# A change to a kernel

A Trainium2 kernel in raw Bass. Each change is traced through the code before it is run; then its result is given, and at the end why.

## The inputs

From the reference program:

~~~python
kernel_name = 'mk_dlrm_tower_d1_rec_r8_e07e4a'
~~~

The reference program's inputs, by name, type and shape:

~~~text
dense_ctx: float32 [512, 16]
ids: int32 [512, 27]
tbl_0: float32 [1250, 128]
tbl_1: float32 [12500, 128]
tbl_2: float32 [1250, 128]
tbl_3: float32 [1250, 128]
tbl_4: float32 [1000, 128]
tbl_5: float32 [1000, 128]
tbl_6: float32 [1000, 128]
tbl_7: float32 [12500, 128]
tbl_8: float32 [12500, 128]
tbl_9: float32 [125000, 128]
tbl_10: float32 [1000, 128]
tbl_11: float32 [1250, 128]
tbl_12: float32 [12500, 128]
tbl_13: float32 [12500, 128]
tbl_14: float32 [1000, 128]
tbl_15: float32 [1250, 128]
tbl_16: float32 [12500, 128]
tbl_17: float32 [1250, 128]
tbl_18: float32 [1000, 128]
tbl_19: float32 [1250, 128]
tbl_20: float32 [12500, 128]
tbl_21: float32 [12500, 128]
tbl_22: float32 [1000, 128]
tbl_23: float32 [1000, 128]
tbl_24: float32 [1000, 128]
tbl_25: float32 [1250, 128]
tbl_26: float32 [1250, 128]
W_top1: float32 [367, 512]
b_top1: float32 [512]
W_top2: float32 [512, 256]
b_top2: float32 [256]
W_top3: float32 [256, 1]
~~~

## The kernel

This version passes the check below.

~~~python
import numpy as np
import concourse.bass as bass
from concourse import mybir
from contextlib import ExitStack
B = 512
F = 27
D = 128
ND = 16
H1, H2 = 512, 256
P = 128
T = B // P
SLOT = 32
GS = P // SLOT
GROUPS = P // GS
UNIT = 8
UNITS = GROUPS // UNIT
Q = P // SLOT
K1 = 7
BANK = 512
ROWS_OH = 1000
CH = 8
CR = ROWS_OH // CH
ONEHOT = [4, 5, 6, 10, 14, 18]
X = len(ONEHOT)
NT = 4
GATHERED = [f for f in range(F) if f not in ONEHOT]
NGF = len(GATHERED)
ORDER = ONEHOT + GATHERED
TG = [(a, min(a + 4, NGF)) for a in range(0, NGF, 4)]
NTG = len(TG)
MC = H1 // P
MC2 = H2 // P
def tower(nc, ids, ids_t, dense_t, tbls, w1, w2, cols, y):
    fp32 = mybir.dt.float32
    i32 = mybir.dt.int32
    ALU = mybir.AluOpType
    ACT = mybir.ActivationFunctionType
    with ExitStack() as ctx:
        def sb(name, shape, dt=fp32):
            return ctx.enter_context(nc.sbuf_tensor(name, shape, dt))
        def pb(name, shape):
            return ctx.enter_context(nc.psum_tensor(name, shape, fp32))
        def sem(name):
            return ctx.enter_context(nc.semaphore(name))
        ids_sb = sb("ids_sb", [P, T, F], i32)
        ids_bc = sb("ids_bc", [CR, X, B], i32)
        tbl_sb = sb("tbl_sb", [CR, NT, CH * D])
        onehot = sb("onehot", [CR, 2, CH, B])
        row_i = sb("row_i", [P, CH], i32)
        row_no = sb("row_no", [P, CH])
        emb = sb("emb", [P, T, NGF, D])
        embT = sb("embT", [P, T, P, SLOT])
        ident = sb("ident", [P, P])
        dots = sb("dots", [P, T, K1, P])
        w1_sb = sb("w1_sb", [P, K1, H1])
        w2_sb = sb("w2_sb", [P, MC, H2])
        cols_sb = sb("cols_sb", [P, MC + 2 * MC2])
        b1_sb = cols_sb[:, 0:MC]
        b2_sb = cols_sb[:, MC:MC + MC2]
        w3_sb = cols_sb[:, MC + MC2:MC + 2 * MC2]
        h1 = sb("h1", [P, MC, P])
        h2 = sb("h2", [P, MC2, P])
        y_sb = sb("y_sb", [1, B])
        tp = pb("tp", [P, 2, BANK])
        gram = [pb(f"gram{i}", [P, 2, BANK]) for i in range(2)]
        half = [pb(f"half{i}", [P, 4, P]) for i in range(2)]
        s_ids = sem("s_ids")
        s_idsbc = sem("s_idsbc")
        s_tbl = [sem(f"s_tbl{n}") for n in range(X)]
        s_w1 = sem("s_w1")
        s_wr = sem("s_wr")
        s_dense = sem("s_dense")
        s_rowi = sem("s_rowi")
        s_row = sem("s_row")
        s_id0 = sem("s_id0")
        s_ident = sem("s_ident")
        s_zero = sem("s_zero")
        s_oh = sem("s_oh")
        s_gat = [[sem(f"s_gat{t}_{g}") for g in range(NTG)] for t in range(T)]
        s_tp = sem("s_tp")
        s_tpfree = sem("s_tpfree")
        s_embA = sem("s_embA")
        s_gram = sem("s_gram")
        s_dotsa = sem("s_dotsa")
        s_dotsv = sem("s_dotsv")
        s_ps1 = sem("s_ps1")
        s_h1a = sem("s_h1a")
        s_h1v = sem("s_h1v")
        s_ps2 = sem("s_ps2")
        s_h2a = sem("s_h2a")
        s_h2v = sem("s_h2v")
        s_ps3 = sem("s_ps3")
        s_y = sem("s_y")
        s_out = sem("s_out")
        block = ctx.enter_context(nc.Block())
        fills = []
        for n in range(X):
            fills.append(("oh", n))
            if n == 2:
                fills += [("tp", 0, g) for g in range(NTG)]
        for t in range(1, T):
            fills += [("tp", t, g) for g in range(NTG)]
        fill_no = {w: i for i, w in enumerate(fills)}
        @block.sync
        def _(sp):
            sp.dma_start(ids_sb[:], ids.rearrange("(t p) f -> p t f", p=P)).then_inc(s_ids, 16)
            for n, f in enumerate(ONEHOT):
                sp.dma_start(ids_bc[:, n, :], ids_t[f:f + 1, :].broadcast_to([CR, B])).then_inc(s_idsbc, 16)
            for n, f in enumerate(ONEHOT):
                if n >= NT:
                    sp.wait_ge(s_tp, fill_no[("oh", n - NT)] + 1)
                sp.dma_start(tbl_sb[:, n % NT, :], tbls[f].rearrange("(p c) d -> p (c d)", c=CH)).then_inc(s_tbl[n], 16)
            sp.wait_ge(s_y, T)
            sp.dma_start(y, y_sb[:, :]).then_inc(s_out, 16)
            sp.wait_ge(s_out, 16)
        @block.gpsimd
        def _(pool):
            nc.gpsimd.iota(row_i[:], pattern=[[1, CH]], base=0, channel_multiplier=CH).then_inc(s_rowi, 1)
            nc.gpsimd.memset(ident[:], 0.0).then_inc(s_id0, 1)
            pool.wait_ge(s_id0, 1)
            nc.gpsimd.affine_select(out=ident[:], in_=ident[:], compare_op=ALU.not_equal, fill=1.0, base=0,
                                    pattern=[[-1, P]], channel_multiplier=1).then_inc(s_ident, 1)
            pool.wait_ge(s_ids, 16)
            for t in range(T):
                for g, (a, e) in enumerate(TG):
                    for n in range(a, e):
                        f = GATHERED[n]
                        nc.gpsimd.indirect_dma_start(
                            out=emb[:, t, n, :], out_offset=None, in_=tbls[f],
                            in_offset=bass.IndirectOffsetOnAxis(ap=ids_sb[:, t, f:f + 1], axis=0),
                        ).then_inc(s_gat[t][g], 16)
        def evac_fill(eng, copy, what):
            i = fill_no[what]
            eng.wait_ge(s_tp, i + 1)
            if what[0] == "oh":
                n = what[1]
                copy(embT[:, :, :, n].rearrange("p t b -> p (t b)"), tp[:, i % 2, :]).then_inc(s_tpfree if i % 2 == 0 else s_embA, 1)
            else:
                _, t, g = what
                a, e = TG[g]
                copy(embT[:, t, :, X + a:X + e],
                     tp[:, i % 2, 0:(e - a) * P].rearrange("p (f b) -> p b f", f=e - a)).then_inc(
                         s_tpfree if i % 2 == 0 else s_embA, 1)
        def evac_unit(eng, copy, t, u, samples, final):
            i = t * UNITS + u
            eng.wait_ge(s_gram, i + 1)
            for s in samples:
                for q in range(Q):
                    nk = min(K1, F - 1 - K1 * q)
                    src = gram[i % 2][SLOT * s:SLOT * s + F, :, 0:4 * GS * F].rearrange(
                        "p h (g s j) -> p h g s j", g=4, s=GS)[:, :, :, s, K1 * q:K1 * q + nk]
                    dst = dots[SLOT * q:SLOT * q + F, t, 0:nk, :].rearrange(
                        "p k (u h g s) -> p u h g s k", u=UNITS, h=2, g=4)[:, u, :, :, s, :]
                    last = copy(dst, src)
            last.then_inc(final, 1)
        @block.vector
        def _(dve):
            nc.vector.memset(dots[:], 0.0).then_inc(s_zero, 1)
            nc.vector.memset(embT[:, :, :, F:SLOT].rearrange("p t b s -> p (t b) s"), 0.0).then_inc(s_zero, 1)
            dve.wait_ge(s_rowi, 1)
            nc.vector.tensor_copy(row_no[:], row_i[:]).then_inc(s_row, 1)
            dve.wait_ge(s_row, 1)
            dve.wait_ge(s_zero, 2)
            dve.wait_ge(s_idsbc, 16 * X)
            def make_onehot(n):
                if n >= 2:
                    dve.wait_ge(s_tp, fill_no[("oh", n - 2)] + 1)
                for c in range(CH):
                    nc.vector.tensor_scalar(onehot[:, n % 2, c, :], ids_bc[:, n, :], row_no[0:CR, c:c + 1], None,
                                            ALU.is_equal).then_inc(s_oh, 1)
            made = 0
            for i, what in enumerate(fills):
                if what[0] == "oh":
                    while made < min(X, what[1] + 2):
                        make_onehot(made)
                        made += 1
                elif what[1] > 0:
                    break
                if i % 2 == 0:
                    evac_fill(dve, nc.vector.tensor_copy, what)
            for t in range(T):
                if t > 0:
                    for g in range(NTG):
                        if fill_no[("tp", t, g)] % 2 == 0:
                            evac_fill(dve, nc.vector.tensor_copy, ("tp", t, g))
                for u in range(UNITS):
                    evac_unit(dve, nc.vector.tensor_copy, t, u, (2, 3), s_dotsv)
                dve.wait_ge(s_ps1, t * 2 + 2)
                for m in (2, 3):
                    nc.vector.tensor_scalar(h1[:, m, :], half[1][:, m - 2, :], b1_sb[:, m:m + 1], 0.0, ALU.add,
                                            ALU.max).then_inc(s_h1v, 1)
                dve.wait_ge(s_ps2, t * MC2 + 2)
                nc.vector.tensor_scalar(h2[:, 1, :], half[1][:, 2, :], b2_sb[:, 1:2], 0.0, ALU.add,
                                        ALU.max).then_inc(s_h2v, 1)
                dve.wait_ge(s_ps3, t + 1)
                nc.vector.tensor_copy(y_sb[:, t * P:(t + 1) * P], half[0][0:1, 3, :]).then_inc(s_y, 1)
        @block.scalar
        def _(act):
            act.dma_start(w1_sb[:], w1).then_inc(s_w1, 16)
            act.dma_start(w2_sb[:], w2.rearrange("(c p) n -> p c n", p=P)).then_inc(s_wr, 16)
            act.dma_start(cols_sb[:], cols).then_inc(s_wr, 16)
            act.wait_ge(s_zero, 2)
            act.dma_start(dots[3 * SLOT:3 * SLOT + ND, :, K1 - 1, :],
                          dense_t.rearrange("n (t b) -> n t b", t=T)).then_inc(s_dense, 16)
            for i, what in enumerate(fills):
                if what[0] == "tp" and what[1] > 0:
                    break
                if i % 2 == 1:
                    evac_fill(act, nc.scalar.copy, what)
            act.wait_ge(s_wr, 32)
            for t in range(T):
                if t > 0:
                    for g in range(NTG):
                        if fill_no[("tp", t, g)] % 2 == 1:
                            evac_fill(act, nc.scalar.copy, ("tp", t, g))
                for u in range(UNITS):
                    evac_unit(act, nc.scalar.copy, t, u, (0, 1), s_dotsa)
                act.wait_ge(s_ps1, t * 2 + 1)
                for m in (0, 1):
                    nc.scalar.activation(h1[:, m, :], half[0][:, m, :], ACT.Relu, bias=b1_sb[:, m:m + 1]).then_inc(s_h1a, 1)
                act.wait_ge(s_ps2, t * MC2 + 1)
                nc.scalar.activation(h2[:, 0, :], half[0][:, 2, :], ACT.Relu, bias=b2_sb[:, 0:1]).then_inc(s_h2a, 1)
        @block.tensor
        def _(pe):
            def tp_free(i):
                if i >= 2:
                    pe.wait_ge(s_tpfree if i % 2 == 0 else s_embA, i // 2)
            def one_hot(n):
                i = fill_no[("oh", n)]
                tp_free(i)
                pe.wait_ge(s_tbl[n], 16)
                for c in range(CH):
                    pe.wait_ge(s_oh, n * CH + c + 1)
                    last = nc.tensor.matmul(tp[:, i % 2, :], tbl_sb[:, n % NT, c * D:(c + 1) * D], onehot[:, n % 2, c, :],
                                            start=(c == 0), stop=(c == CH - 1))
                last.then_inc(s_tp, 1)
            def transposes(t, g):
                i = fill_no[("tp", t, g)]
                tp_free(i)
                a, e = TG[g]
                pe.wait_ge(s_gat[t][g], 16 * (e - a))
                for n in range(a, e):
                    last = nc.tensor.transpose(tp[:, i % 2, (n - a) * P:(n - a + 1) * P], emb[:, t, n, :], ident[:])
                last.then_inc(s_tp, 1)
            pe.wait_ge(s_ident, 1)
            for what in fills:
                if what[0] == "oh":
                    one_hot(what[1])
                elif what[1] == 0:
                    transposes(0, what[2])
            for t in range(T):
                if t > 0:
                    for g in range(NTG):
                        transposes(t, g)
                n_even = (fill_no[("tp", t, NTG - 1)] + 2) // 2
                n_odd = (fill_no[("tp", t, NTG - 1)] + 1) // 2
                if t == 0:
                    n_even = (fill_no[("oh", X - 1)] + 2) // 2
                    n_odd = (fill_no[("oh", X - 1)] + 1) // 2
                    pe.wait_ge(s_zero, 2)
                pe.wait_ge(s_tpfree, n_even)
                pe.wait_ge(s_embA, n_odd)
                for u in range(UNITS):
                    i = t * UNITS + u
                    if i >= 2:
                        pe.wait_ge(s_dotsa, i - 1)
                        pe.wait_ge(s_dotsv, i - 1)
                    for g in range(UNIT):
                        b0 = (u * UNIT + g) * GS
                        last = nc.tensor.matmul(gram[i % 2][:, g // 4, (g % 4) * GS * F:(g % 4 + 1) * GS * F],
                                                embT[:, t, b0:b0 + GS, :].rearrange("p b s -> p (b s)"),
                                                embT[:, t, b0:b0 + GS, 0:F],
                                                start=True, stop=True)
                    last.then_inc(s_gram, 1)
                if t == 0:
                    pe.wait_ge(s_w1, 16)
                    pe.wait_ge(s_wr, 32)
                    pe.wait_ge(s_dense, 16)
                pe.wait_ge(s_dotsa, UNITS * (t + 1))
                pe.wait_ge(s_dotsv, UNITS * (t + 1))
                if t > 0:
                    pe.wait_ge(s_y, t)
                for m in range(MC):
                    for k in range(K1):
                        last = nc.tensor.matmul(half[m // 2][:, m % 2, :], w1_sb[:, k, m * P:(m + 1) * P], dots[:, t, k, :],
                                                start=(k == 0), stop=(k == K1 - 1))
                    if m % 2 == 1:
                        last.then_inc(s_ps1, 1)
                for m2 in range(MC2):
                    for m in range(MC):
                        pe.wait_ge(s_h1a if m < 2 else s_h1v, 2 * t + 2)
                        last = nc.tensor.matmul(half[m2][:, 2, :], w2_sb[:, m, m2 * P:(m2 + 1) * P],
                                                h1[:, m, :], start=(m == 0), stop=(m == MC - 1))
                    last.then_inc(s_ps2, 1)
                for m2 in range(MC2):
                    pe.wait_ge(s_h2a if m2 == 0 else s_h2v, t + 1)
                    last = nc.tensor.matmul(half[0][0:1, 3, :], w3_sb[:, m2:m2 + 1], h2[:, m2, :],
                                            start=(m2 == 0), stop=(m2 == MC2 - 1))
                last.then_inc(s_ps3, 1)
def kernel(**inputs):
    import concourse.bacc as bacc
    from concourse.bass_utils import run_bass_kernel_spmd as run
    nc = bacc.Bacc("TRN2", target_bir_lowering=False, num_devices=1)
    arrays = {}
    def give(name, a):
        a = np.ascontiguousarray(a)
        arrays[name] = a
        return nc.dram_tensor(name, a.shape, mybir.dt.from_np(a.dtype), kind="ExternalInput").ap()
    w_top1 = np.asarray(inputs["W_top1"])
    w1 = np.zeros((P, K1, H1), w_top1.dtype)
    for j in range(F - 1):
        for i in range(j + 1, F):
            hi, lo = max(ORDER[i], ORDER[j]), min(ORDER[i], ORDER[j])
            w1[SLOT * (j // K1) + i, j % K1] = w_top1[hi * (hi - 1) // 2 + lo]
    w1[3 * SLOT:3 * SLOT + ND, K1 - 1] = w_top1[F * (F - 1) // 2:]
    ids = give("ids_dram", inputs["ids"])
    ids_t = give("ids_t_dram", np.asarray(inputs["ids"]).T)
    dense_t = give("dense_t_dram", np.asarray(inputs["dense_ctx"]).T)
    tbls = [give(f"tbl_{f}_dram", inputs[f"tbl_{f}"]) for f in range(F)]
    w1 = give("w1_dram", w1)
    w2 = give("w2_dram", inputs["W_top2"])
    columns = [np.asarray(inputs[n]).reshape(-1, P) for n in ("b_top1", "b_top2", "W_top3")]
    cols = give("cols_dram", np.concatenate(columns).T)
    y = nc.dram_tensor("y_dram", (B, 1), mybir.dt.float32, kind="ExternalOutput").ap()
    tower(nc, ids, ids_t, dense_t, tbls, w1, w2, cols, y.rearrange("b o -> o b"))
    r = run(nc, [arrays], core_ids=[0])
    return r.results[0]["y_dram"]
~~~

## The check

Each version is built for the chip and then run in the instruction-level simulator with its race detector on. The run must end, and the outputs must be finite and agree with the reference within bounds. A version can fail by a data race, a semaphore race, a deadlock, NaN or inf, wrong values, a read of memory that it has not written, or a refusal by the build. The simulator fills memory that was never written with NaN and refuses most reads of bytes that still belong to an earlier tile.

## Change 1, to the kernel above

~~~diff
--- before.py
+++ after.py
@@ -14,9 +14,13 @@
 GROUPS = P // GS
 UNIT = 8
 UNITS = GROUPS // UNIT
+US = UNIT * GS
 Q = P // SLOT
-K1 = 7
 BANK = 512
+HALF = (F - 1) // 2
+MERGED = HALF + 1
+K1 = -(-MERGED // Q)
+DENSE_Q, DENSE_K = Q - 1, MERGED - K1 * (Q - 1)
 ROWS_OH = 1000
 CH = 8
 CR = ROWS_OH // CH
@@ -24,17 +28,29 @@
 X = len(ONEHOT)
 NT = 4
 GATHERED = [f for f in range(F) if f not in ONEHOT]
-NGF = len(GATHERED)
+NG = len(GATHERED)
 ORDER = ONEHOT + GATHERED
-TG = [(a, min(a + 4, NGF)) for a in range(0, NGF, 4)]
+TRANS = 4
+TG = [(a, min(a + TRANS, NG)) for a in range(0, NG, TRANS)]
 NTG = len(TG)
 MC = H1 // P
 MC2 = H2 // P
-def tower(nc, ids, ids_t, dense_t, tbls, w1, w2, cols, y):
-    fp32 = mybir.dt.float32
-    i32 = mybir.dt.int32
+def fill_order():
+    early = [("tr", t, g) for t in (0, 1) for g in range(NTG)]
+    order = []
+    for n in range(X):
+        order.append(("oh", n))
+        if n >= 2:
+            order += early[:3]
+            early = early[3:]
+    return order + early + [("tr", t, g) for t in range(2, T) for g in range(NTG)]
+def tower(nc, ids, ids_t, dense_t, tbls, w1, w2, cols, pick, y):
+    fp32, bf16, i32, u16 = (mybir.dt.float32, mybir.dt.bfloat16, mybir.dt.int32, mybir.dt.uint16)
     ALU = mybir.AluOpType
     ACT = mybir.ActivationFunctionType
+    FILLS = fill_order()
+    FILL_NO = {w: i for i, w in enumerate(FILLS)}
+    EARLY = [w for w in FILLS if w[0] == "oh" or w[1] < 2]
     with ExitStack() as ctx:
         def sb(name, shape, dt=fp32):
             return ctx.enter_context(nc.sbuf_tensor(name, shape, dt))
@@ -44,83 +60,89 @@
             return ctx.enter_context(nc.semaphore(name))
         ids_sb = sb("ids_sb", [P, T, F], i32)
         ids_bc = sb("ids_bc", [CR, X, B], i32)
-        tbl_sb = sb("tbl_sb", [CR, NT, CH * D])
+        table = sb("table", [CR, NT, CH * D])
         onehot = sb("onehot", [CR, 2, CH, B])
-        row_i = sb("row_i", [P, CH], i32)
+        row_int = sb("row_int", [P, CH], i32)
         row_no = sb("row_no", [P, CH])
-        emb = sb("emb", [P, T, NGF, D])
+        emb = sb("emb", [P, T, NG, D])
         embT = sb("embT", [P, T, P, SLOT])
-        ident = sb("ident", [P, P])
-        dots = sb("dots", [P, T, K1, P])
+        ident = sb("ident", [P, P], bf16)
+        dots = sb("dots", [P, T, 2, K1, P])
+        pick_sb = sb("pick_sb", [P, K1], i32)
         w1_sb = sb("w1_sb", [P, K1, H1])
         w2_sb = sb("w2_sb", [P, MC, H2])
         cols_sb = sb("cols_sb", [P, MC + 2 * MC2])
         b1_sb = cols_sb[:, 0:MC]
         b2_sb = cols_sb[:, MC:MC + MC2]
         w3_sb = cols_sb[:, MC + MC2:MC + 2 * MC2]
-        h1 = sb("h1", [P, MC, P])
-        h2 = sb("h2", [P, MC2, P])
+        h1 = sb("h1", [P, MC, 2 * P])
+        h2 = sb("h2", [P, MC2, 2 * P])
         y_sb = sb("y_sb", [1, B])
-        tp = pb("tp", [P, 2, BANK])
-        gram = [pb(f"gram{i}", [P, 2, BANK]) for i in range(2)]
-        half = [pb(f"half{i}", [P, 4, P]) for i in range(2)]
-        s_ids = sem("s_ids")
-        s_idsbc = sem("s_idsbc")
-        s_tbl = [sem(f"s_tbl{n}") for n in range(X)]
-        s_w1 = sem("s_w1")
-        s_wr = sem("s_wr")
-        s_dense = sem("s_dense")
-        s_rowi = sem("s_rowi")
-        s_row = sem("s_row")
-        s_id0 = sem("s_id0")
-        s_ident = sem("s_ident")
-        s_zero = sem("s_zero")
-        s_oh = sem("s_oh")
-        s_gat = [[sem(f"s_gat{t}_{g}") for g in range(NTG)] for t in range(T)]
-        s_tp = sem("s_tp")
-        s_tpfree = sem("s_tpfree")
-        s_embA = sem("s_embA")
-        s_gram = sem("s_gram")
-        s_dotsa = sem("s_dotsa")
-        s_dotsv = sem("s_dotsv")
-        s_ps1 = sem("s_ps1")
-        s_h1a = sem("s_h1a")
-        s_h1v = sem("s_h1v")
-        s_ps2 = sem("s_ps2")
-        s_h2a = sem("s_h2a")
-        s_h2v = sem("s_h2v")
-        s_ps3 = sem("s_ps3")
-        s_y = sem("s_y")
-        s_out = sem("s_out")
+        fill = pb("fill", [P, 2, BANK])
+        gram = [pb(f"gram{i}", [P, UNIT, P]) for i in range(2)]
+        layer = [pb(f"layer{i}", [P, BANK]) for i in range(2)]
+        emb_h = emb[:].bitcast(bf16).rearrange("p t n (d h) -> p t n h d", h=2)
+        fill_h = fill[:].bitcast(bf16).rearrange("p i (n h b) -> p i n h b", h=2, b=P)
+        fill_u = fill[:].bitcast(u16).rearrange("p i (n h b) -> p i b n h", h=2, b=P)
+        embT_u = embT[:].bitcast(u16).rearrange("p t b (s h) -> p t b s h", h=2)
+        ids_in = sem("ids_in")
+        idsbc_in = [sem(f"idsbc_in{n}") for n in range(X)]
+        table_in = [sem(f"table_in{n}") for n in range(X)]
+        w1_in = sem("w1_in")
+        rest_in = sem("rest_in")
+        dense_in = sem("dense_in")
+        gathered = [[sem(f"gathered{t}_{g}") for g in range(NTG)] for t in range(T)]
+        row_made = sem("row_made")
+        row_ready = sem("row_ready")
+        ident_zero = sem("ident_zero")
+        ident_ready = sem("ident_ready")
+        zeros_ready = sem("zeros_ready")
+        onehot_ready = sem("onehot_ready")
+        filled = sem("filled")
+        taken_v = sem("taken_v")
+        taken_a = sem("taken_a")
+        gram_ready = sem("gram_ready")
+        dots_a = sem("dots_a")
+        dots_v = sem("dots_v")
+        merged = sem("merged")
+        layer1_ready = sem("layer1_ready")
+        h1_a = sem("h1_a")
+        h1_v = sem("h1_v")
+        layer2_ready = sem("layer2_ready")
+        h2_a = sem("h2_a")
+        h2_v = sem("h2_v")
+        layer3_ready = sem("layer3_ready")
+        y_ready = sem("y_ready")
+        y_out = sem("y_out")
         block = ctx.enter_context(nc.Block())
-        fills = []
-        for n in range(X):
-            fills.append(("oh", n))
-            if n == 2:
-                fills += [("tp", 0, g) for g in range(NTG)]
-        for t in range(1, T):
-            fills += [("tp", t, g) for g in range(NTG)]
-        fill_no = {w: i for i, w in enumerate(fills)}
         @block.sync
         def _(sp):
-            sp.dma_start(ids_sb[:], ids.rearrange("(t p) f -> p t f", p=P)).then_inc(s_ids, 16)
+            sp.dma_start(ids_sb[:], ids.rearrange("(t p) f -> p t f", p=P)).then_inc(ids_in, 16)
             for n, f in enumerate(ONEHOT):
-                sp.dma_start(ids_bc[:, n, :], ids_t[f:f + 1, :].broadcast_to([CR, B])).then_inc(s_idsbc, 16)
-            for n, f in enumerate(ONEHOT):
+                if n == NT:
+                    sp.dma_start(w1_sb[:], w1).then_inc(w1_in, 16)
                 if n >= NT:
-                    sp.wait_ge(s_tp, fill_no[("oh", n - NT)] + 1)
-                sp.dma_start(tbl_sb[:, n % NT, :], tbls[f].rearrange("(p c) d -> p (c d)", c=CH)).then_inc(s_tbl[n], 16)
-            sp.wait_ge(s_y, T)
-            sp.dma_start(y, y_sb[:, :]).then_inc(s_out, 16)
-            sp.wait_ge(s_out, 16)
+                    sp.wait_ge(filled, FILL_NO[("oh", n - NT)] + 1)
+                sp.dma_start(ids_bc[:, n, :], ids_t[f:f + 1, :].broadcast_to([CR, B])).then_inc(idsbc_in[n], 16)
+                sp.dma_start(table[:, n % NT, :], tbls[f].rearrange("(p c) d -> p (c d)", c=CH)).then_inc(
+                    table_in[n], 16)
+            sp.dma_start(w2_sb[:], w2.rearrange("(c p) n -> p c n", p=P)).then_inc(rest_in, 16)
+            sp.dma_start(cols_sb[:], cols).then_inc(rest_in, 16)
+            sp.dma_start(pick_sb[:], pick).then_inc(rest_in, 16)
+            sp.wait_ge(zeros_ready, 2)
+            sp.dma_start(dots[DENSE_Q * SLOT:DENSE_Q * SLOT + ND, :, 0, DENSE_K, :],
+                         dense_t.rearrange("n (t b) -> n t b", t=T)).then_inc(dense_in, 16)
+            sp.wait_ge(y_ready, 3)
+            sp.dma_start(y, y_sb[:, :]).then_inc(y_out, 16)
+            sp.wait_ge(y_out, 16)
         @block.gpsimd
         def _(pool):
-            nc.gpsimd.iota(row_i[:], pattern=[[1, CH]], base=0, channel_multiplier=CH).then_inc(s_rowi, 1)
-            nc.gpsimd.memset(ident[:], 0.0).then_inc(s_id0, 1)
-            pool.wait_ge(s_id0, 1)
+            nc.gpsimd.iota(row_int[:], pattern=[[1, CH]], base=0, channel_multiplier=CH).then_inc(row_made, 1)
+            nc.gpsimd.memset(ident[:], 0.0).then_inc(ident_zero, 1)
+            pool.wait_ge(ident_zero, 1)
             nc.gpsimd.affine_select(out=ident[:], in_=ident[:], compare_op=ALU.not_equal, fill=1.0, base=0,
-                                    pattern=[[-1, P]], channel_multiplier=1).then_inc(s_ident, 1)
-            pool.wait_ge(s_ids, 16)
+                                    pattern=[[-1, P]], channel_multiplier=1).then_inc(ident_ready, 1)
+            pool.wait_ge(ids_in, 16)
             for t in range(T):
                 for g, (a, e) in enumerate(TG):
                     for n in range(a, e):
@@ -128,175 +150,188 @@
                         nc.gpsimd.indirect_dma_start(
                             out=emb[:, t, n, :], out_offset=None, in_=tbls[f],
                             in_offset=bass.IndirectOffsetOnAxis(ap=ids_sb[:, t, f:f + 1], axis=0),
-                        ).then_inc(s_gat[t][g], 16)
-        def evac_fill(eng, copy, what):
-            i = fill_no[what]
-            eng.wait_ge(s_tp, i + 1)
+                        ).then_inc(gathered[t][g], 16)
+        def take_fill(eng, copy, taken, what):
+            i = FILL_NO[what]
+            eng.wait_ge(filled, i + 1)
             if what[0] == "oh":
-                n = what[1]
-                copy(embT[:, :, :, n].rearrange("p t b -> p (t b)"), tp[:, i % 2, :]).then_inc(s_tpfree if i % 2 == 0 else s_embA, 1)
+                copy(embT[:, :, :, what[1]].rearrange("p t b -> p (t b)"), fill[:, i % 2, :]).then_inc(taken, 1)
             else:
                 _, t, g = what
                 a, e = TG[g]
-                copy(embT[:, t, :, X + a:X + e],
-                     tp[:, i % 2, 0:(e - a) * P].rearrange("p (f b) -> p b f", f=e - a)).then_inc(
-                         s_tpfree if i % 2 == 0 else s_embA, 1)
-        def evac_unit(eng, copy, t, u, samples, final):
+                copy(embT_u[:, t, :, X + a:X + e, :], fill_u[:, i % 2, :, 0:e - a, :]).then_inc(taken, 1)
+        def take_unit(eng, copy, taken, t, u, samples):
             i = t * UNITS + u
-            eng.wait_ge(s_gram, i + 1)
+            eng.wait_ge(gram_ready, i + 1)
             for s in samples:
                 for q in range(Q):
-                    nk = min(K1, F - 1 - K1 * q)
-                    src = gram[i % 2][SLOT * s:SLOT * s + F, :, 0:4 * GS * F].rearrange(
-                        "p h (g s j) -> p h g s j", g=4, s=GS)[:, :, :, s, K1 * q:K1 * q + nk]
-                    dst = dots[SLOT * q:SLOT * q + F, t, 0:nk, :].rearrange(
-                        "p k (u h g s) -> p u h g s k", u=UNITS, h=2, g=4)[:, u, :, :, s, :]
+                    nk = min(K1, MERGED - K1 * q)
+                    c = SLOT * s + K1 * q
+                    one = gram[i % 2][SLOT * s:SLOT * (s + 1), :, c:c + nk]
+                    src = bass.AP(tensor=one.tensor, offset=one.offset, ap=[one.ap[0], one.ap[1], [HALF, 2], one.ap[2]])
+                    dst = dots[SLOT * q:SLOT * (q + 1), t, :, 0:nk, u * US:(u + 1) * US].rearrange(
+                        "p h k (g s) -> p s g h k", s=GS)[:, s]
                     last = copy(dst, src)
-            last.then_inc(final, 1)
+            last.then_inc(taken, 1)
         @block.vector
         def _(dve):
-            nc.vector.memset(dots[:], 0.0).then_inc(s_zero, 1)
-            nc.vector.memset(embT[:, :, :, F:SLOT].rearrange("p t b s -> p (t b) s"), 0.0).then_inc(s_zero, 1)
-            dve.wait_ge(s_rowi, 1)
-            nc.vector.tensor_copy(row_no[:], row_i[:]).then_inc(s_row, 1)
-            dve.wait_ge(s_row, 1)
-            dve.wait_ge(s_zero, 2)
-            dve.wait_ge(s_idsbc, 16 * X)
             def make_onehot(n):
+                dve.wait_ge(idsbc_in[n], 16)
                 if n >= 2:
-                    dve.wait_ge(s_tp, fill_no[("oh", n - 2)] + 1)
+                    dve.wait_ge(filled, FILL_NO[("oh", n - 2)] + 1)
                 for c in range(CH):
                     nc.vector.tensor_scalar(onehot[:, n % 2, c, :], ids_bc[:, n, :], row_no[0:CR, c:c + 1], None,
-                                            ALU.is_equal).then_inc(s_oh, 1)
-            made = 0
-            for i, what in enumerate(fills):
-                if what[0] == "oh":
-                    while made < min(X, what[1] + 2):
-                        make_onehot(made)
-                        made += 1
-                elif what[1] > 0:
-                    break
+                                            ALU.is_equal).then_inc(onehot_ready, 1)
+            def take_tile(t):
+                for u in range(UNITS):
+                    i = t * UNITS + u
+                    take_unit(dve, nc.vector.tensor_copy, dots_v, t, u, (2, 3))
+                    dve.wait_ge(dots_v, i + 1)
+                    dve.wait_ge(dots_a, i + 1)
+                    b = slice(u * US, (u + 1) * US)
+                    nc.vector.copy_predicated(dots[:, t, 0, :, b], pick_sb[:].unsqueeze(2).broadcast_to([P, K1, US]),
+                                              dots[:, t, 1, :, b]).then_inc(merged, 1)
+            def layers(r, t0, t1):
+                n = (t1 - t0) * P
+                dve.wait_ge(layer1_ready, 2 * r + 2)
+                for m in (2, 3):
+                    nc.vector.tensor_scalar(h1[:, m, 0:n], layer[1][:, (m - 2) * n:(m - 1) * n], b1_sb[:, m:m + 1],
+                                            0.0, ALU.add, ALU.max).then_inc(h1_v, 1)
+                dve.wait_ge(layer2_ready, 2 * r + 2)
+                nc.vector.tensor_scalar(h2[:, 1, 0:n], layer[1][:, 0:n], b2_sb[:, 1:2], 0.0, ALU.add,
+                                        ALU.max).then_inc(h2_v, 1)
+                dve.wait_ge(layer3_ready, r + 1)
+                nc.vector.tensor_copy(y_sb[:, t0 * P:t1 * P], layer[0][0:1, 2 * P:2 * P + n]).then_inc(y_ready, 1)
+            dve.wait_ge(row_made, 1)
+            nc.vector.tensor_copy(row_no[:], row_int[:]).then_inc(row_ready, 1)
+            dve.wait_ge(row_ready, 1)
+            make_onehot(0)
+            make_onehot(1)
+            nc.vector.memset(embT[:, :, :, F:SLOT].rearrange("p t b s -> p (t b) s"), 0.0).then_inc(zeros_ready, 1)
+            nc.vector.memset(dots[DENSE_Q * SLOT:P, :, :, DENSE_K:K1, :].rearrange("p t h k b -> p (t h) (k b)"),
+                             0.0).then_inc(zeros_ready, 1)
+            for i, what in enumerate(EARLY):
                 if i % 2 == 0:
-                    evac_fill(dve, nc.vector.tensor_copy, what)
-            for t in range(T):
-                if t > 0:
-                    for g in range(NTG):
-                        if fill_no[("tp", t, g)] % 2 == 0:
-                            evac_fill(dve, nc.vector.tensor_copy, ("tp", t, g))
-                for u in range(UNITS):
-                    evac_unit(dve, nc.vector.tensor_copy, t, u, (2, 3), s_dotsv)
-                dve.wait_ge(s_ps1, t * 2 + 2)
-                for m in (2, 3):
-                    nc.vector.tensor_scalar(h1[:, m, :], half[1][:, m - 2, :], b1_sb[:, m:m + 1], 0.0, ALU.add,
-                                            ALU.max).then_inc(s_h1v, 1)
-                dve.wait_ge(s_ps2, t * MC2 + 2)
-                nc.vector.tensor_scalar(h2[:, 1, :], half[1][:, 2, :], b2_sb[:, 1:2], 0.0, ALU.add,
-                                        ALU.max).then_inc(s_h2v, 1)
-                dve.wait_ge(s_ps3, t + 1)
-                nc.vector.tensor_copy(y_sb[:, t * P:(t + 1) * P], half[0][0:1, 3, :]).then_inc(s_y, 1)
+                    take_fill(dve, nc.vector.tensor_copy, taken_v, what)
+                if what[0] == "oh" and what[1] + 2 < X:
+                    make_onehot(what[1] + 2)
+            dve.wait_ge(rest_in, 48)
+            take_tile(0)
+            take_tile(1)
+            layers(0, 0, 2)
+            for t in (2, 3):
+                for g in range(NTG):
+                    if FILL_NO[("tr", t, g)] % 2 == 0:
+                        take_fill(dve, nc.vector.tensor_copy, taken_v, ("tr", t, g))
+                take_tile(t)
+                layers(t - 1, t, t + 1)
         @block.scalar
         def _(act):
-            act.dma_start(w1_sb[:], w1).then_inc(s_w1, 16)
-            act.dma_start(w2_sb[:], w2.rearrange("(c p) n -> p c n", p=P)).then_inc(s_wr, 16)
-            act.dma_start(cols_sb[:], cols).then_inc(s_wr, 16)
-            act.wait_ge(s_zero, 2)
-            act.dma_start(dots[3 * SLOT:3 * SLOT + ND, :, K1 - 1, :],
-                          dense_t.rearrange("n (t b) -> n t b", t=T)).then_inc(s_dense, 16)
-            for i, what in enumerate(fills):
-                if what[0] == "tp" and what[1] > 0:
-                    break
+            def take_tile(t):
+                for u in range(UNITS):
+                    take_unit(act, nc.scalar.copy, dots_a, t, u, (0, 1))
+            def layers(r, t0, t1):
+                n = (t1 - t0) * P
+                act.wait_ge(layer1_ready, 2 * r + 1)
+                for m in (0, 1):
+                    nc.scalar.activation(h1[:, m, 0:n], layer[0][:, m * n:(m + 1) * n], ACT.Relu,
+                                         bias=b1_sb[:, m:m + 1]).then_inc(h1_a, 1)
+                act.wait_ge(layer2_ready, 2 * r + 1)
+                nc.scalar.activation(h2[:, 0, 0:n], layer[0][:, 0:n], ACT.Relu, bias=b2_sb[:, 0:1]).then_inc(h2_a, 1)
+            for i, what in enumerate(EARLY):
                 if i % 2 == 1:
-                    evac_fill(act, nc.scalar.copy, what)
-            act.wait_ge(s_wr, 32)
-            for t in range(T):
-                if t > 0:
-                    for g in range(NTG):
-                        if fill_no[("tp", t, g)] % 2 == 1:
-                            evac_fill(act, nc.scalar.copy, ("tp", t, g))
-                for u in range(UNITS):
-                    evac_unit(act, nc.scalar.copy, t, u, (0, 1), s_dotsa)
-                act.wait_ge(s_ps1, t * 2 + 1)
-                for m in (0, 1):
-                    nc.scalar.activation(h1[:, m, :], half[0][:, m, :], ACT.Relu, bias=b1_sb[:, m:m + 1]).then_inc(s_h1a, 1)
-                act.wait_ge(s_ps2, t * MC2 + 1)
-                nc.scalar.activation(h2[:, 0, :], half[0][:, 2, :], ACT.Relu, bias=b2_sb[:, 0:1]).then_inc(s_h2a, 1)
+                    take_fill(act, nc.scalar.copy, taken_a, what)
+            act.wait_ge(rest_in, 48)
+            act.wait_ge(zeros_ready, 2)
+            take_tile(0)
+            take_tile(1)
+            layers(0, 0, 2)
+            for t in (2, 3):
+                for g in range(NTG):
+                    if FILL_NO[("tr", t, g)] % 2 == 1:
+                        take_fill(act, nc.scalar.copy, taken_a, ("tr", t, g))
+                take_tile(t)
+                layers(t - 1, t, t + 1)
         @block.tensor
         def _(pe):
-            def tp_free(i):
+            def bank_free(i):
                 if i >= 2:
-                    pe.wait_ge(s_tpfree if i % 2 == 0 else s_embA, i // 2)
+                    pe.wait_ge(taken_v if i % 2 == 0 else taken_a, i // 2)
             def one_hot(n):
-                i = fill_no[("oh", n)]
-                tp_free(i)
-                pe.wait_ge(s_tbl[n], 16)
+                i = FILL_NO[("oh", n)]
+                bank_free(i)
+                pe.wait_ge(table_in[n], 16)
                 for c in range(CH):
-                    pe.wait_ge(s_oh, n * CH + c + 1)
-                    last = nc.tensor.matmul(tp[:, i % 2, :], tbl_sb[:, n % NT, c * D:(c + 1) * D], onehot[:, n % 2, c, :],
-                                            start=(c == 0), stop=(c == CH - 1))
-                last.then_inc(s_tp, 1)
+                    pe.wait_ge(onehot_ready, n * CH + c + 1)
+                    last = nc.tensor.matmul(fill[:, i % 2, :], table[:, n % NT, c * D:(c + 1) * D],
+                                            onehot[:, n % 2, c, :], start=(c == 0), stop=(c == CH - 1))
+                last.then_inc(filled, 1)
             def transposes(t, g):
-                i = fill_no[("tp", t, g)]
-                tp_free(i)
+                i = FILL_NO[("tr", t, g)]
+                bank_free(i)
                 a, e = TG[g]
-                pe.wait_ge(s_gat[t][g], 16 * (e - a))
+                pe.wait_ge(gathered[t][g], 16 * (e - a))
                 for n in range(a, e):
-                    last = nc.tensor.transpose(tp[:, i % 2, (n - a) * P:(n - a + 1) * P], emb[:, t, n, :], ident[:])
-                last.then_inc(s_tp, 1)
-            pe.wait_ge(s_ident, 1)
-            for what in fills:
-                if what[0] == "oh":
-                    one_hot(what[1])
-                elif what[1] == 0:
-                    transposes(0, what[2])
-            for t in range(T):
-                if t > 0:
-                    for g in range(NTG):
-                        transposes(t, g)
-                n_even = (fill_no[("tp", t, NTG - 1)] + 2) // 2
-                n_odd = (fill_no[("tp", t, NTG - 1)] + 1) // 2
-                if t == 0:
-                    n_even = (fill_no[("oh", X - 1)] + 2) // 2
-                    n_odd = (fill_no[("oh", X - 1)] + 1) // 2
-                    pe.wait_ge(s_zero, 2)
-                pe.wait_ge(s_tpfree, n_even)
-                pe.wait_ge(s_embA, n_odd)
+                    for h in range(2):
+                        last = nc.tensor.transpose(fill_h[:, i % 2, n - a, h, :], emb_h[:, t, n, h, :], ident[:])
+                last.then_inc(filled, 1)
+            def products(t):
+                done = max(FILL_NO[("tr", t, NTG - 1)], FILL_NO[("oh", X - 1)]) + 1
+                pe.wait_ge(taken_v, (done + 1) // 2)
+                pe.wait_ge(taken_a, done // 2)
                 for u in range(UNITS):
                     i = t * UNITS + u
                     if i >= 2:
-                        pe.wait_ge(s_dotsa, i - 1)
-                        pe.wait_ge(s_dotsv, i - 1)
+                        pe.wait_ge(dots_a, i - 1)
+                        pe.wait_ge(dots_v, i - 1)
                     for g in range(UNIT):
-                        b0 = (u * UNIT + g) * GS
-                        last = nc.tensor.matmul(gram[i % 2][:, g // 4, (g % 4) * GS * F:(g % 4 + 1) * GS * F],
-                                                embT[:, t, b0:b0 + GS, :].rearrange("p b s -> p (b s)"),
-                                                embT[:, t, b0:b0 + GS, 0:F],
-                                                start=True, stop=True)
-                    last.then_inc(s_gram, 1)
-                if t == 0:
-                    pe.wait_ge(s_w1, 16)
-                    pe.wait_ge(s_wr, 32)
-                    pe.wait_ge(s_dense, 16)
-                pe.wait_ge(s_dotsa, UNITS * (t + 1))
-                pe.wait_ge(s_dotsv, UNITS * (t + 1))
-                if t > 0:
-                    pe.wait_ge(s_y, t)
+                        b = (u * UNIT + g) * GS
+                        both = embT[:, t, b:b + GS, :].rearrange("p b s -> p (b s)")
+                        last = nc.tensor.matmul(gram[i % 2][:, g, :], both, both, start=True, stop=True)
+                    last.then_inc(gram_ready, 1)
+            def layers(r, t0, t1):
+                n = (t1 - t0) * P
+                if r > 0:
+                    pe.wait_ge(y_ready, r)
+                pe.wait_ge(merged, UNITS * t1)
                 for m in range(MC):
                     for k in range(K1):
-                        last = nc.tensor.matmul(half[m // 2][:, m % 2, :], w1_sb[:, k, m * P:(m + 1) * P], dots[:, t, k, :],
+                        last = nc.tensor.matmul(layer[m // 2][:, m % 2 * n:(m % 2 + 1) * n],
+                                                w1_sb[:, k, m * P:(m + 1) * P], dots[:, t0:t1, 0, k, :],
                                                 start=(k == 0), stop=(k == K1 - 1))
                     if m % 2 == 1:
-                        last.then_inc(s_ps1, 1)
+                        last.then_inc(layer1_ready, 1)
                 for m2 in range(MC2):
                     for m in range(MC):
-                        pe.wait_ge(s_h1a if m < 2 else s_h1v, 2 * t + 2)
-                        last = nc.tensor.matmul(half[m2][:, 2, :], w2_sb[:, m, m2 * P:(m2 + 1) * P],
-                                                h1[:, m, :], start=(m == 0), stop=(m == MC - 1))
-                    last.then_inc(s_ps2, 1)
+                        pe.wait_ge(h1_a if m < 2 else h1_v, 2 * r + 2)
+                        if m == 0 and m2 == 1:
+                            pe.wait_ge(h1_v, 2 * r + 2)
+                        last = nc.tensor.matmul(layer[m2][:, 0:n], w2_sb[:, m, m2 * P:(m2 + 1) * P], h1[:, m, 0:n],
+                                                start=(m == 0), stop=(m == MC - 1))
+                    last.then_inc(layer2_ready, 1)
                 for m2 in range(MC2):
-                    pe.wait_ge(s_h2a if m2 == 0 else s_h2v, t + 1)
-                    last = nc.tensor.matmul(half[0][0:1, 3, :], w3_sb[:, m2:m2 + 1], h2[:, m2, :],
+                    pe.wait_ge(h2_a if m2 == 0 else h2_v, r + 1)
+                    last = nc.tensor.matmul(layer[0][0:1, 2 * P:2 * P + n], w3_sb[:, m2:m2 + 1], h2[:, m2, 0:n],
                                             start=(m2 == 0), stop=(m2 == MC2 - 1))
-                last.then_inc(s_ps3, 1)
+                last.then_inc(layer3_ready, 1)
+            pe.wait_ge(ident_ready, 1)
+            for what in EARLY:
+                if what[0] == "oh":
+                    one_hot(what[1])
+                else:
+                    transposes(what[1], what[2])
+            pe.wait_ge(zeros_ready, 2)
+            products(0)
+            products(1)
+            pe.wait_ge(w1_in, 16)
+            pe.wait_ge(rest_in, 48)
+            pe.wait_ge(dense_in, 16)
+            layers(0, 0, 2)
+            for t in (2, 3):
+                for g in range(NTG):
+                    transposes(t, g)
+                products(t)
+                layers(t - 1, t, t + 1)
 def kernel(**inputs):
     import concourse.bacc as bacc
     from concourse.bass_utils import run_bass_kernel_spmd as run
@@ -308,11 +343,14 @@
         return nc.dram_tensor(name, a.shape, mybir.dt.from_np(a.dtype), kind="ExternalInput").ap()
     w_top1 = np.asarray(inputs["W_top1"])
     w1 = np.zeros((P, K1, H1), w_top1.dtype)
-    for j in range(F - 1):
-        for i in range(j + 1, F):
+    pick = np.zeros((P, K1), np.int32)
+    for j in range(F):
+        c = j if j < HALF else j - HALF
+        for i in ((j + r) % F for r in range(1, HALF + 1)):
             hi, lo = max(ORDER[i], ORDER[j]), min(ORDER[i], ORDER[j])
-            w1[SLOT * (j // K1) + i, j % K1] = w_top1[hi * (hi - 1) // 2 + lo]
-    w1[3 * SLOT:3 * SLOT + ND, K1 - 1] = w_top1[F * (F - 1) // 2:]
+            w1[SLOT * (c // K1) + i, c % K1] = w_top1[hi * (hi - 1) // 2 + lo]
+            pick[SLOT * (c // K1) + i, c % K1] = j >= HALF
+    w1[DENSE_Q * SLOT:DENSE_Q * SLOT + ND, DENSE_K] = w_top1[F * (F - 1) // 2:]
     ids = give("ids_dram", inputs["ids"])
     ids_t = give("ids_t_dram", np.asarray(inputs["ids"]).T)
     dense_t = give("dense_t_dram", np.asarray(inputs["dense_ctx"]).T)
@@ -321,7 +359,8 @@
     w2 = give("w2_dram", inputs["W_top2"])
     columns = [np.asarray(inputs[n]).reshape(-1, P) for n in ("b_top1", "b_top2", "W_top3")]
     cols = give("cols_dram", np.concatenate(columns).T)
+    pick = give("pick_dram", pick)
     y = nc.dram_tensor("y_dram", (B, 1), mybir.dt.float32, kind="ExternalOutput").ap()
-    tower(nc, ids, ids_t, dense_t, tbls, w1, w2, cols, y.rearrange("b o -> o b"))
+    tower(nc, ids, ids_t, dense_t, tbls, w1, w2, cols, pick, y.rearrange("b o -> o b"))
     r = run(nc, [arrays], core_ids=[0])
     return r.results[0]["y_dram"]
~~~

### Trace

1. The diff, in order.
   - Constants: `HALF`=13, `MERGED`=14, `K1`=4, `DENSE_Q`=3, `DENSE_K`=2, `US`=32.
   - `fill_order` interleaves transposes of tiles 0 and 1 with the one-hot fills.
   - Buffers: `dots` gains an axis of 2, `ident` becomes bf16, `pick_sb` is new, `h1`/`h2` double, PSUM becomes `fill`, `gram`, `layer`. bf16/u16 views are added and semaphores renamed.
   - sync: `ids_bc`, `w1`, `w2`, `cols`, `pick` and the dense DMA all issue here.
   - `take_fill` copies u16, and `take_unit` copies two column bands.
   - vector: memsets move and narrow, `copy_predicated` is added, layers run on two tiles and then one.
   - scalar and tensor: matching restructuring, 128-wide gram matmuls, paired half transposes.
   - Host: `w1` layout and `pick` mask.

2. Space. PSUM: `fill` is 2 banks, each `gram` is 8·128·4 = 4 KiB = 2 banks, each `layer` 1. The sum is 2+4+2 = 8 banks, which fits. SBUF bytes per partition: 432 + 12288 + 16384 + 32768 + 64 + 43008 + 65536 + 256 + 16384 + 16 + 8192 + 4096 + 32 + 4096 + 2048 + 2048 = 207648, below about 208 KiB by about 5 KiB.

3. Fill order. oh0=0, oh1=1, oh2=2, tr(0,0..2)=3..5, oh3=6, tr(0,3..5)=7..9, oh4=10, tr(1,0..2)=11..13, oh5=14, tr(1,3..5)=15..17. Even fills go to the vector engine, odd ones to scalar. Does `bank_free(i)` count right? Fill 3 waits `taken_a`>=1 (fill 1); fill 16 waits `taken_v`>=8 (fills 0..14 even). Right. `products(0)` uses done = max(9,14)+1 = 15, so `taken_v`>=8 and `taken_a`>=7. `products(1)` uses 18: 9 and 9. Both cover their columns.

4. Deadlock in the one-hot chain? The vector engine makes 0 and 1 first, then `make_onehot(what[1] + 2)` after each one-hot fill. `make_onehot(3)` waits `filled`>=2, and fill 1 needs only one-hot 1. `make_onehot(5)` waits `filled`>=7, given by oh3, already made. The table DMA for n=4 waits `filled`>=1, for n=5 `filled`>=2. No cycle.

5. The half transposes. `emb_h` selects every second bf16, `fill_h` writes 128 contiguous bf16 per half, beginning on a 4-byte boundary with even length. The PSUM page of the Trainium skill says transposes write the input dtype uncast, and that such even, unit-step runs land at their own addresses. The u16 reads from PSUM are element-aligned, output is SBUF, and u16 values are exact in fp32. The low halves read as bf16 can have NaN patterns; whether the simulator objects to them is not printed, so some risk stays. The result bits reassemble as fp32.

6. `take_unit` geometry. `c` = 32s+4q; q=3 has nk=2, columns 12..13 and 25..26. Source is [32, 8, 2, nk], destination after `[:, s]` is [32, 8, 2, nk]: equal. Scalar reads partitions 0..63 and vector 64..127 of the gram banks, so the quadrants differ and the PSUM collision rule is respected. All 128 gram rows are written by the 128x128 product, whose padding comes from zeroed `embT` columns 27..31.

7. Is all of `dots` written? Groups q=0..2 receive k 0..3 from copies; q=3 receives k 0..1, and the memset covers partitions 96..127, k 2..3, both halves. PE waits `zeros_ready`>=2 before the grams, so every merge follows the memsets.

8. Pick algebra. Column c holds j=c for rows c+1..c+13 and j=c+13 for rows c+14..c+26 modulo 27. These are disjoint, and c=13 holds only j=26. Dense sits at c=14, where `pick` is 0 and w1 has the dense rows. All 351 pairs appear once.

9. Who touches the dense bytes? sync issues, after `sp.wait_ge(zeros_ready, 2)`, a DMA into `dots[96:112, :, 0, 2, :]`, with `.then_inc(dense_in, 16)`. The vector engine then runs `nc.vector.copy_predicated(dots[:, t, 0, :, b], ...)`, whose destination is all 128 partitions and all k 0..3. For t=0, u=0 that includes partitions 96..111, k=2, samples 0..31: the DMA's own destination bytes. The former copies ended at k=4 for q=3 and left the dense column k=6 alone, so this overlap is new.

10. Does a wait order them? The only reader of `dense_in` is `pe.wait_ge(dense_in, 16)`, after `products(0)` and `products(1)`. Vector waits before unit 0: `rest_in`>=48, `gram_ready`>=1, `dots_v`>=1, `dots_a`>=1. `rest_in` counts the w2, cols and pick DMAs, issued earlier than the dense one. `gram_ready` comes from PE before its dense wait. Scalar waits only `rest_in` and `zeros_ready`. So for tiles 0 and 1, all eight merges are unordered with the dense DMA. Issue order does not help: the DMA page of the Trainium skill makes the completion semaphore the available ordering.

11. Could the mask excuse it? `pick` is 0 there, so the values are meant to survive; yet the destination pattern names those bytes, and on this trace the detector sees two writers without an order. The skill does not say how predicated writes are accounted. Tiles 2 and 3 are ordered, as PE waits for dense before their grams.

12. Layers. r=0: n=256, `layer[0]` holds m=0,1. Layer 2 into bank 0 waits `h1_a`>=2; into bank 1 waits `h1_v`>=2 by the added line. Layer 3 into 256..511 of bank 0 waits `h2_a`>=1, so scalar's read is over. Round r waits `y_ready`>=r; the last y DMA waits 3, with rounds 0,1,2. These close.

13. Other sync items. Each `idsbc_in[n]` has one producer, `rest_in` is waited at its full total, and `h1` rewriting follows the next `layer1_ready`, behind PE's older reads. No semaphore ambiguity appears.

14. Weighing. The unordered pair, dense DMA against `copy_predicated` in tiles 0 and 1, exists on every schedule. It does not depend on the numbers, which would probably come out right in the usual timing. The remaining doubts are NaN patterns in the half transposes and a detector that honours the mask. The forecast is a data race on `dots`.

Verdict before the run: it fails with a data race (chance of passing: 22 in 100).

### Result

The version failed with a data race.

~~~text
RaceCondition: Single-core race (core 0)
WRITE(dots) without proper synchronization with prior op WRITE(dots) that updates dense_in to 16, but this WRITE only waited on dense_in >= 0. The prior op is SDMA packets on HWDGE queue of SP (qSPDynamicHW) engines 0,1,2,3,4,5,6,7,8,9,10,11,12,13,14,15 (#17 on engine 0).
Prior Instruction I-72 :  SP DMACopy wait:S[zeros_ready]>=2 out=[dt.float32@dots_set+393472:[[4096, 16], [1024, 4], [1, 128]]] in=[dt.float32@dense_t_dram_set:[[128, 64], [1, 1], [1, 128]]] queue=qSPDynamicHW mode=Copy oob_is_err=True cce_op=AluOpType.bypass single_packet=False ant_dge_precooked=False  update:S[dense_in]+=16
Current Instruction I-432 : DVE CopyPredicated wait:S[dots_a]>=1 out=[dt.float32@dots_set:[[4096, 128], [128, 4], [1, 32]]] in=[dt.int32@pick_sb_set:[[4, 128], [1, 4], [0, 32]], dt.float32@dots_set+512:[[4096, 128], [128, 4], [1, 32]]]  update:S[merged]++1
~~~

## Trying a fix

Step 10 found it: I-72 is the dense DMA that raises `dense_in` to 16, and I-432 the vector engine's `CopyPredicated` on `dots`, known only to `dense_in` >= 0. The vector engine needs its own wait for 16 before `take_tile(0)`; later merges inherit it.

~~~diff
--- before.py
+++ after.py
@@ -217,4 +217,5 @@
                     make_onehot(what[1] + 2)
             dve.wait_ge(rest_in, 48)
+            dve.wait_ge(dense_in, 16)
             take_tile(0)
             take_tile(1)
~~~

All 16 merges now follow the dense DMA's full count of 16. No cycle arises: that DMA waits for `zeros_ready`, raised before the early fills, and sits behind table DMAs that need only earlier fills. No space or count changes. A second fault may still hide in the merge's predicated write, the two-tile layers or the half transposes, but their printed waits close, so a pass is likely. Chance of passing: 88 in 100.

The patched version passed the check.

The run confirms that the vector engine's missing wait was the fault and that nothing else fails the check; the patched version was not run on a chip. The patch cures it and keeps the whole change. It orders slightly more than the fault needs: tile 0's first vector copies, which leave the dense bytes alone, now wait too. A wait inside `take_tile`, just before the first `copy_predicated`, would spare them.

## Why change 1 failed

The rule is the detector's: two writes to the same bytes need an order. The DMA page of the Trainium skill adds that only the full completion count shows the data landed. Before the change no engine rewrote the dense column after its DMA, so PE's wait, as reader, was enough.

Chip harm is unclear: `pick` is 0 at the dense rows, so a truly masked write would leave them alone. If the write is masked in that way, the added wait only satisfies the detector.

The trace in hindsight. Steps 9 and 10 decided it, and the cause is the reported one.

Step 10 is false in "Scalar waits only `rest_in` and `zeros_ready`": before its first `dots_a` increment scalar also waits on `filled` and `gram_ready`. Its list of vector waits likewise leaves out `row_made`, `row_ready`, `idsbc_in` and `filled`. None of these carries the dense DMA, so the finding stands.

Step 11's doubt is settled for the detector: it reports the write although the mask is 0 there. Step 5's NaN doubt is settled for this check alone, since the patched version keeps the half transposes. Step 1 is too wide in "`take_fill` copies u16" and "memsets move and narrow": the one-hot branch still copies fp32, and only the `dots` memset narrows. The trace named no second fault, and the patched version showed none.

To carry over. When a change adds an engine write, such as a predicated merge, list every DMA that writes any byte its destination names, masked bytes included for this detector. Then find a chain of waits that puts one write after the other: the DMA's full count on a path to the writing engine, or that engine's semaphore on a path to the DMA's issue. A wait by the final reader alone does not order the two writes.
